# A change to a kernel

A Trainium2 kernel in raw Bass. Each change is traced through the code before it is run; then its result is given, and at the end why.

## The inputs

From the reference program:

~~~python
kernel_name = 'mk_flamingo_gated_d2_seqx_r8_9a86ac'
~~~

The reference program's inputs, by name, type and shape:

~~~text
x: float32 [4, 256, 256]
ctx_512: float32 [4, 256, 64]
g_xattn: float32 [2]
g_ffn: float32 [2]
L0_xattn_W0: float32 [8, 64, 32]
L0_xattn_a_self0: float32 [8, 32]
L0_xattn_a_neigh0: float32 [8, 32]
L0_xattn_b0: float32 [8, 32]
L0_xattn_W1: float32 [8, 256, 32]
L0_xattn_a_self1: float32 [8, 32]
L0_xattn_a_neigh1: float32 [8, 32]
L0_xattn_b1: float32 [8, 32]
L0_ffn_gate_w: float32 [704, 256]
L0_ffn_up_w: float32 [704, 256]
L0_ffn_down_w: float32 [256, 704]
L0_ffn_gate_s: float32 [704]
L0_ffn_up_s: float32 [704]
L0_ffn_down_s: float32 [256]
L1_xattn_Wq: float32 [64, 64]
L1_xattn_Wk: float32 [64, 64]
L1_xattn_gamma_raw: float32 []
L1_ffn_gate_w: float32 [8, 256]
L1_ffn_w1: float32 [8, 512, 256]
L1_ffn_w2: float32 [8, 256, 512]
L1_ffn_w3: float32 [8, 512, 256]
~~~

## The kernel

This version passes the check below. Parts that the changes do not touch are left out, as marked.

~~~python
from contextlib import ExitStack
import concourse.bass as bass
from concourse import mybir
F32, I32, U32, BF16 = mybir.dt.float32, mybir.dt.int32, mybir.dt.uint32, mybir.dt.bfloat16
ALU = mybir.AluOpType
ACT = mybir.ActivationFunctionType
AX = mybir.AxisListType
P = 128
B, N, C = 4, 256, 256
T = B * N // P
D = 64
H, FO = 8, 32
WX = H * FO + 2 * H
INTER = 704
IT = -(-INTER // P)
# ... lines 16 to 21 stand in the diff
PAIRS_MIN, PAIRS_MAX = SLOTS // P // 2, (NB - 1) // 2
PAD = 4096
HT = T // 2
# ... lines 25 to 28 left out
def rows(ap):
# ... lines 30 to 33 left out
    return flat.rearrange("(a n) -> a n", a=1).to_broadcast([P, n])
def build(nc, x_in, ctx_in, ctxT_in, g_xattn, g_ffn, gamma, w0_in, w0T_in, b0_in, w1_in, w1T_in, a_in, b1_in,
          gw_in, uw_in, dw_in, gs_in, us_in, ds_in, wq_in, wk_in, rg_in, e1_in, e3_in, e2_in,
          out, force_general=False):
    xn3_dram = nc.dram_tensor("xn3_rows", [B * N, C], F32, kind="Internal").ap()
    ctx = ExitStack()
    with ctx:
        def sb(name, shape, dt=F32):
            return ctx.enter_context(nc.sbuf_tensor(name, shape, dt))
        def sem(name):
            return ctx.enter_context(nc.semaphore(name))
        PS = ctx.enter_context(nc.psum_tensor("PS", [P, 8, 512], F32))
        ident = sb("ident", [P, P])
        ones = sb("ones", [P, P])
        before = sb("before", [P, P])
# ... lines 49 to 79 left out
        at = (7 * 1024, 3 * 1024)
        mask = [e1[:, a:a + 1024].rearrange("p (t c) -> p t c", t=HT) for a in (7 * 1024, 4 * 1024)]
        hot = [e3[:, a:a + 1024].rearrange("p (t c) -> p t c", t=HT) for a in at]
        hotT = [e2[:, a:a + 1024].rearrange("p (b m c) -> p b m c", b=2, m=2) for a in at]
# ... lines 84 to 94 left out
        hT = sb("hT", [P, IT, HN])
        w0T = wbuf[:, 0, 0:2 * D].rearrange("p (k n) -> p k n", k=2)
        avec = wbuf[:, 0, 2 * D:2 * D + 4 * 2 * H].rearrange("p (l k n) -> p l k n", l=2, k=2)
        w1T = wbuf[:, 1, :].rearrange("p (k n) -> p k n", k=2)
        z = [zb, zc]
# ... lines 100 to 106 stand in the diff
        veps = sb("veps", [P, HT])
        rstd = sb("rstd", [P, HT])
        top = sb("top", [P, HT, 8])
        lead = sb("lead", [P, 2, HT])
# ... lines 111 to 117 stand in the diff
        gEa = h0T[0][:, 0, :].rearrange("p (a n) -> p a n", a=2)
        gEb = h0T[0][:, 1, :].rearrange("p (a n) -> p a n", a=2)
        gnm = sb("gnm", [P, 2])
# ... lines 121 to 135 left out
        nb = sb("nb", [P, E, E])
        nblk = sb("nblk", [P, E])
        incl = sb("incl", [P, E])
# ... lines 139 to 144 stand in the diff
        run = sb("run", [P, E, T])
        same_e = sb("same_e", [P, E, T])
        slf = sb("slf", [P, 2 * T])
        sli = sb("sli", [P, 2 * T], I32)
        sji = sb("sji", [P, 2 * T], I32)
        spi = sb("spi", [P, 2 * T], I32)
# ... lines 151 to 176 left out
        consts = sem("consts")
# ... lines 178 to 184 left out
        qk_done = sem("qk_done")
        qk_copied = sem("qk_copied")
# ... lines 187 to 192 stand in the diff
        wa_done = sem("wa_done")
        wa_copied = sem("wa_copied")
# ... lines 195 to 217 left out
        xnT_copied = sem("xnT_copied")
# ... lines 219 to 250 left out
        hhT_copied = sem("hhT_copied")
        y_done = sem("y_done")
# ... lines 253 to 275 stand in the diff
        order = lambda names: {stage: n for n, stage in enumerate(s for s in SCHEDULE if s[0] in names)}
        LN = order(("pick", "norm_ffn", "attn_stats", "moe_stats"))
        XT = order(("turn_ffn", "turn_moe"))
# ... lines 279 to 281 left out
        def pairs_in_use(engine):
            engine.wait_ge(blocks_ready, 1)
            return engine.value_load(blocks[0:1, 1:2], min_val=PAIRS_MIN, max_val=PAIRS_MAX)
        block = ctx.enter_context(nc.Block())
        @block.sync
        def _(sp):
# ... lines 288 to 297 left out
            for w, src in ((gw, gw_in), (uw, uw_in)):
                sp.dma_start(w[:, :, :], src.rearrange("(k p) n -> p k n", p=P)).then_inc(ffn_loaded, 16)
            for v, src in ((gs, gs_in), (us, us_in)):
                sp.dma_start(v[:, :], src).then_inc(ffn_loaded, 16)
# ... lines 302 to 306 left out
            def load_expert(e):
                for w, src in ((e1, e1_in), (e3, e3_in), (e2, e2_in)):
                    sp.dma_start(w[:, e * 1024:(e + 1) * 1024], src[e]).then_inc(experts_loaded, 16)
# ... lines 310 to 314 left out
            for p, (t, n) in enumerate(PARTS):
# ... lines 316 to 322 left out
                sp.wait_ge(xn_ready, XT["turn_moe", p] + 1)
# ... lines 324 to 328 left out
        def _(pool):
            done = [0]
            def own(ins):
                done[0] += 1
                ins.then_inc(pool_done, 1)
                pool.wait_ge(pool_done, done[0])
            pool.memset(ones[:, :], 1.0).then_inc(consts, 1)
            pool.memset(nhalf[:, :], -0.5).then_inc(consts, 1)
            pool.memset(one8[:, :], 1.0).then_inc(consts, 1)
            own(pool.memset(ident[:, :], 0.0))
            pool.affine_select(out=ident[:, :], in_=ident[:, :], compare_op=ALU.not_equal, fill=1.0,
                               base=0, pattern=[[-1, P]], channel_multiplier=1).then_inc(consts, 1)
            own(pool.memset(before[:, :], 1.0))
            pool.affine_select(out=before[:, :], in_=before[:, :], compare_op=ALU.is_gt, fill=0.0,
                               base=0, pattern=[[1, P]], channel_multiplier=-1).then_inc(consts, 1)
            small = dict(allow_small_or_imprecise_dtypes=True)
            pool.iota(iota_p[:, :], [[1, P]], base=0, channel_multiplier=0, **small).then_inc(consts, 1)
            pool.iota(iota_e[:, :], [[1, E]], base=0, channel_multiplier=0, **small).then_inc(consts, 1)
            pool.iota(iota_q[:, :], [[P, E]], base=0, channel_multiplier=0, **small).then_inc(consts, 1)
            pool.iota(iota_b[:, :], [[1, NL]], base=0, channel_multiplier=0, **small).then_inc(consts, 1)
            own(pool.memset(same_e[:, :, :], 1.0))
            pool.memset(same_e[:, :, 0], 0.0).then_inc(consts, 1)
            pool.iota(token[:, 0, :], [[0, 2], [1, T]], base=1, channel_multiplier=0, **small).then_inc(consts, 1)
# ... lines 352 to 358 stand in the diff
                                   nhalf[:, 0:tiles], ALU.pow).then_inc(rstd_ready, 1)
            def gather(j, q):
                pool.tensor_copy(gidx[q][:, :], idsu[:, bass.ds(j, 1)]).then_inc(gidx_set, 1)
                pool.wait_ge(gidx_set, j + 1)
                pool.sem_inc(pool_passed)
                pool.indirect_dma_start(
                    out=xg[q], out_offset=None, in_=xn3_dram,
                    in_offset=bass.IndirectOffsetOnAxis(ap=gidx[q][:, 0:1], axis=0),
                    bounds_check=bound, oob_is_err=False).then_inc(gathered[q], 16)
            def scatter(j, q):
                pool.tensor_copy(sidx[q][:, :], idsu[:, bass.ds(j, 1)]).then_inc(sidx_set, 1)
# ... lines 370 to 372 left out
                pool.indirect_dma_start(
                    out=out, out_offset=bass.IndirectOffsetOnAxis(ap=sidx[q][:, 0:1], axis=0),
                    in_=yv[q], in_offset=None,
                    bounds_check=bound, oob_is_err=False, compute_op=ALU.add).then_inc(scattered[q], 16)
            bound = pool.to_reg(B * N - 1)
# ... lines 378 to 385 left out
            def pair(i, first=False):
# ... lines 387 to 407 left out
        def _(act):
# ... lines 409 to 420 left out
            def queries(h):
# ... lines 422 to 427 left out
            def sims(h):
                for q in range(4):
                    act.wait_ge(sim_done, q + 1)
                    act.activation(sim[:, 2 * q:2 * q + 2, :], PS[:, q, :].rearrange("p (a n) -> p a n", a=2),
                                   copy, scale=1.0 / 16.0).then_inc(sim_copied, 1)
            def logits(h):
                act.wait_ge(wa_done, 1)
                act.activation(w0x[:, H * FO:WX], PS[0:D, 0, 0:2 * H], copy)
                act.activation(w1x[:, :, H * FO:WX], PS[:, 0, 2 * H:6 * H].rearrange("p (k n) -> p k n", k=2),
                               copy).then_inc(wa_copied, 1)
# ... lines 438 to 445 stand in the diff
            def graph_hot(h):
                for b in range(2):
# ... lines 448 to 450 left out
            def graph_first(h):
                act.wait_ge(g0_done, h + 1)
                act.activation(g0T[h][:, :], PS[0:D, BANK[h], :], copy).then_inc(g0_copied, 1)
            def graph_hidden(h):
                act.wait_ge(gat_loaded, 16 * 4)
                act.wait_ge(h0_done, h + 1)
                for k in range(2):
                    ins = act.activation(z[h][:, k * HN:(k + 1) * HN], PS[:, BANK[h] + k, :], ACT.Exp, bias=b0[:, k:k + 1])
                ins.then_inc(h0_exp, 1)
            def graph_feat(h):
# ... lines 461 to 463 left out
            def graph_out(h):
                act.wait_ge(out1_done, h + 1)
                act.activation(z[h][:, :], PS[:, BANK[h]:BANK[h] + 2, :].rearrange("p b n -> p (b n)"), ACT.Exp).then_inc(out1_exp, 1)
            def general_path(h):
                sem_g = general[h]
                with act.Fori(0, 2) as b:
                    start = b * BATCH_STEPS + 1
                    for at in (PRE_STEPS, PRE_STEPS + H * HEAD_STEPS + MID_STEPS):
                        with act.Fori(0, H) as hd:
                            act.wait_ge(sem_g, start + hd * HEAD_STEPS + (at + 6))
                            act.activation(gEa[:, 0, :], gEb[:, 0, :], ACT.Exp, bias=gnm[:, 0:1],
                                           accum_out=gsum[:, 0:1])
                            act.activation(gEa[:, 1, :], gEb[:, 1, :], ACT.Exp, bias=gnm[:, 1:2],
                                           accum_out=gsum[:, 1:2]).then_inc(sem_g, 1)
                        act.wait_ge(sem_g, start + (at + H * HEAD_STEPS + 2))
                        act.activation(gEb[:, :, :], gEa[:, :, :], ACT.Exp).then_inc(sem_g, 1)
                act.wait_ge(sem_g, 1 + 2 * BATCH_STEPS)
            def graph_check(h):
                act.wait_ge(flag_ready, h + 1)
                r = act.value_load(flag[0:1, h:h + 1], min_val=0, max_val=1)
                with act.If(r):
                    general_path(h)
            def turn_ffn(h):
                act.wait_ge(xnT_done, XT["turn_ffn", h] + 1)
                act.activation(xnT[:, h, :, :], PS[:, 6:8, :], copy).then_inc(xnT_copied, 1)
            def turn_moe(p):
                t, n = PARTS[p]
                bank, at = TURN_BANK[p], (t % HT) * P
                act.wait_ge(xnT_done, XT["turn_moe", p] + 1)
                act.wait_ge(ffn_u_done, IT * (t // HT + 1))
                act.activation(xnT[:, t // HT, :, at:at + n * P], PS[:, bank:bank + 2, 0:n * P], copy)\
                   .then_inc(xnT_copied, 1)
            def ffn_up(h, it):
                n = h * IT + it
                M = min(P, INTER - it * P)
                act.wait_ge(ffn_g_done, n + 1)
                if n == 0:
                    act.wait_ge(scales_ready, 1)
                if n >= 2:
# ... lines 503 to 509 stand in the diff
                if name in steps:
                    steps[name](*at)
# ... lines 512 to 525 left out
            def scale_y(j, q):
                act.wait_ge(y_done, j + 1)
                act.wait_ge(coef_ready, 1)
                act.activation(yv[q], PS[:, 6 + q, 0:C], copy,
                               scale=coef[:, bass.ds(j, 1)]).then_inc(y_scaled, 1)
# ... lines 531 to 533 left out
            def pair(i, first=False):
# ... lines 535 to 554 left out
        def _(dve):
            done = [0]
            def own(ins):
                done[0] += 1
                ins.then_inc(dve_done, 1)
                dve.wait_ge(dve_done, done[0])
            def mark(ins):
                done[0] += 1
                ins.then_inc(dve_done, 1)
                return done[0]
            def after(n):
                dve.wait_ge(dve_done, n)
            def stats(src, tiles=HT, at=0):
                for i in range(tiles):
                    ins = dve.bn_stats(stat[:, at + i, :], src[:, i, :])
                own(ins)
                for i in range(tiles):
                    ins = dve.bn_aggr(mv[:, at + i, :], stat[:, at + i, :])
                own(ins)
                dve.tensor_scalar(veps[:, at:at + tiles], mv[:, at:at + tiles, 1], EPS, None, ALU.add)\
                   .then_inc(var_ready, 1)
# ... lines 576 to 624 stand in the diff
                dve.wait_ge(x_loaded[h], 16)
                stats(half(x, h))
                deviations(LN["pick", h])
                for i in range(HT):
                    ins = dve.tensor_scalar(mask[h][:, i, :], x[:, h * HT + i, :], mv[:, i, 0:1],
                                            rstd[:, i:i + 1], ALU.subtract, ALU.mult)
                own(ins)
                flat = mask[h].rearrange("p a b -> p (a b)")
                own(dve.tensor_scalar(flat, flat, 1.0, BIG, ALU.subtract, ALU.mult))
# ... lines 634 to 636 left out
                for i in range(HT):
                    ins = dve.tensor_scalar(hot[h][:, i, :], mask[h][:, i, :], top[:, i, 0:1], None, ALU.is_ge)
# ... lines 639 to 641 left out
                dve.tensor_tensor(lead[:, 1, :], top[:, :, 0], top[:, :, 1], ALU.subtract)
                own(dve.tensor_scalar(lead[:, 0, :], lead[:, 0, :], ULPS, LEAD, ALU.mult, ALU.add))
                own(dve.tensor_tensor(good[:, h, 0:HT], lead[:, 1, :], lead[:, 0, :], ALU.is_gt))
            def scales(h):
# ... lines 646 to 654 left out
            def hidden_elu(h):
                dve.wait_ge(h0_exp, h + 1)
                own(dve.tensor_scalar(z[h][:, :], z[h][:, :], 1.0, 1.0, ALU.min, ALU.subtract))
                for k in range(2):
                    ins = dve.scalar_tensor_tensor(out=h0T[h][:, k, :], in0=PS[:, BANK[h] + k, :],
                                                   scalar=b0[:, k:k + 1], in1=z[h][:, k * HN:(k + 1) * HN], op0=ALU.add, op1=ALU.max)
                ins.then_inc(h0_ready, 1)
            def graph_feat(h):
# ... lines 663 to 673 left out
                dve.tensor_scalar(gmin[:, h, 1:2], gmin[:, h, 0:1], -1.0, 1.0 if not force_general else 2.0,
                                  ALU.mult, ALU.add).then_inc(good_ready, 1)
            def graph_elu(h):
# ... lines 677 to 680 left out
            def add_graph(h):
                xh = half(xr, h).rearrange("p t c -> p (t c)")
                dve.scalar_tensor_tensor(out=xh, in0=z[h][:, :], scalar=tg[:, 0:1], in1=xh,
                                         op0=ALU.mult, op1=ALU.add).then_inc(graph_over, 1)
                dve.wait_ge(graph_over, h + 1)
            def general_path(h):
                g = general[h]
                dve.memset(gnm[:, :], 0.0).then_inc(g, 1)
                def step(at, ins):
                    ins.then_inc(g, 1)
                def heads(start, at, b):
                    with dve.Fori(0, H) as hd:
# ... lines 693 to 707 left out
                        dve.tensor_tensor(gEb[:, :, :].rearrange("p a b -> p (a b)"),
                                          gEb[:, :, :].rearrange("p a b -> p (a b)"),
                                          mask[h].rearrange("p a b -> p (a b)")[:, bass.ds(b * (2 * N), 2 * N)],
                                          ALU.add).then_inc(g, 1)
                        dve.wait_ge(g, k + 5)
                        dve.tensor_reduce(gnm[:, :], gEb[:, :, :], AX.X, ALU.max, negate=True).then_inc(g, 1)
# ... lines 714 to 722 left out
                with dve.Fori(0, 2) as b:
                    start = b * BATCH_STEPS + 1
                    dve.wait_ge(g, start)
                    dve.tensor_copy(gctxT[:, :], ctxT[:, bass.ds(b * N + h * HN, N)]).then_inc(g, 1)
# ... lines 727 to 736 left out
                    dve.tensor_scalar(gEa[:, :, :], gEb[:, :, :], -1.0, None, ALU.add).then_inc(g, 1)
                    dve.wait_ge(g, k + 4)
                    for m in range(2):
                        ins = dve.scalar_tensor_tensor(out=gout[:, m, :], in0=PS[:, 6, m * N:(m + 1) * N],
# ... lines 741 to 748 left out
                    dve.tensor_tensor(gout[:, :, :], gout[:, :, :], b1[:, :].unsqueeze(1).to_broadcast([P, 2, C]),
                                      ALU.add).then_inc(g, 1)
# ... lines 751 to 753 left out
                    dve.tensor_scalar(gEa[:, :, :], gEb[:, :, :], -1.0, None, ALU.add).then_inc(g, 1)
# ... lines 755 to 758 left out
            def graph_check(h):
                dve.wait_ge(bad_counted, h + 1)
                dve.tensor_scalar(flag[:, h:h + 1], PS[:, 3, 0:1], 1.0, None, ALU.min).then_inc(flag_ready, 1)
# ... lines 762 to 771 left out
            def norm_ffn(h):
# ... lines 773 to 777 left out
            def ffn_up(h, it):
# ... lines 779 to 786 left out
                dve.scalar_tensor_tensor(out=hT[0:M, it, :], in0=wbuf[0:M, n % 2, :], scalar=cgu[0:M, it:it + 1],
                                         in1=PS[0:M, 2 + n % 2, :], op0=ALU.mult, op1=ALU.mult)\
                   .then_inc(ffn_h_ready, 1)
            def ffn_down(p):
# ... lines 791 to 795 left out
                dve.tensor_tensor(y.rearrange("p (t c) -> p t c", t=n),
                                  PS[:, bank:bank + n // 2, :].rearrange("p b (t c) -> p (b t) c", t=2),
                                  dsr[:, :].unsqueeze(1).to_broadcast([P, n, C]), ALU.mult).then_inc(down_read, 1)
                dve.wait_ge(down_read, p + 1)
                own(dve.tensor_tensor(xp, xp, y, ALU.add))
            def attn_stats(p):
                t, n = PARTS[p]
# ... lines 803 to 810 stand in the diff
                dve.scalar_tensor_tensor(out=rs[:, 1, 0:n], in0=mv[:, cols, 0], scalar=-1.0, in1=rs[:, 0, 0:n],
                                         op0=ALU.mult, op1=ALU.mult)
                own(dve.tensor_scalar(rs[:, 2, 0:n], rs[:, 0, 0:n], 1.0, None, ALU.add))
                for i in range(n):
                    ins = dve.tensor_scalar(xr[:, t + i, :], xr[:, t + i, :], rs[:, 2, i:i + 1],
                                            rs[:, 1, i:i + 1], ALU.mult, ALU.add)
# ... lines 817 to 820 left out
                dve.scalar_tensor_tensor(out=xp, in0=PS[:, bank:bank + n // 2, :].rearrange("p b c -> p (b c)"),
                                         scalar=cc[:, 3:4], in1=xp, op0=ALU.mult, op1=ALU.add)\
# ... lines 823 to 827 left out
            def norm_moe(p):
                t, n = PARTS[p]
                if p == 0:
                    dve.wait_ge(xnT_done, XT["turn_ffn", 1] + 1)
                else:
                    dve.wait_ge(rows_stored, 16)
                    dve.wait_ge(xnT_done, XT["turn_moe", 0] + 1)
                deviations(LN["moe_stats", p])
                normalise(t, n).then_inc(xn_ready, 1)
            def choices(p):
# ... lines 838 to 843 left out
                    ins = dve.max(out=mx8[:, t, :], in_=sc[:, t, :])
                own(ins)
# ... lines 846 to 852 stand in the diff
            for stage in SCHEDULE:
                name, *at = stage
                if name in steps:
                    steps[name](*at)
                search(FILL.get(stage, 0))
            own(dve.tensor_copy(idxf[:, :, :], ix8[:, :, 0:2]))
            by_choice = lambda ap: ap.rearrange("p t k -> p k t").unsqueeze(3).to_broadcast([P, 2, T, E])
            flat4 = lambda a: a[:, :, :, :].rearrange("p k t e -> p (k t e)")
            both = lambda a: a.unsqueeze(1).to_broadcast([P, 2, T, E])
            for k in range(2):
                ins = dve.tensor_tensor(O[:, k], iota_e[:, :].unsqueeze(1).to_broadcast([P, T, E]),
                                        idxf[:, :, k].unsqueeze(2).to_broadcast([P, T, E]), ALU.is_equal)
            own(ins)
            dve.tensor_tensor(Os[:, :, :].rearrange("p e t -> p t e"), O[:, 0], O[:, 1], ALU.add)\
               .then_inc(onehots_ready, 1)
            for k in range(2):
                ins = dve.tensor_tensor(Dk[:, k], mx8[:, :, k].unsqueeze(2).to_broadcast([P, T, E]), sc[:, :, :],
                                        ALU.subtract)
# ... lines 871 to 890 left out
            for k in range(2):
                ins = dve.tensor_tensor(O[:, k], O[:, k], run[:, :, :].rearrange("p e t -> p t e"), ALU.mult)
# ... lines 893 to 901 left out
            for n in range(2):
                ins = dve.tensor_tensor(RH[:, 1 + n], RH[:, 0], token[:, n, :].unsqueeze(2).to_broadcast([P, 2 * T, NL]),
# ... lines 904 to 913 left out
            dve.tensor_tensor(idsu[:, :], lst[:, :], PS[:, 6, NL:2 * NL], ALU.add).then_inc(list_ready, 1)
# ... lines 915 to 917 left out
            dve.tensor_scalar(eoff[:, :], eblk[:, :], float(E - 1), 1024.0, ALU.min, ALU.mult).then_inc(eoff_ready, 1)
# ... lines 919 to 923 left out
            for k in range(2):
                ins = dve.tensor_tensor(Fk[:, k], mx8[:, :, k].unsqueeze(2).to_broadcast([P, T, E]), ab[:, :, :],
# ... lines 926 to 939 left out
            for n in range(3):
                ins = dve.tensor_tensor(RH[:, 3 + n], RH[:, 0], parts[:, n, :].unsqueeze(2).to_broadcast([P, 2 * T, NL]),
# ... lines 942 to 945 left out
            for n in range(1, 3):
                ins = dve.tensor_tensor(coef[:, :], coef[:, :], PS[:, 7, n * NL:(n + 1) * NL], ALU.add)
# ... lines 948 to 950 left out
            def gate(j, me):
                dve.wait_ge(silu_tanh, j + 1)
                dve.scalar_tensor_tensor(out=wbuf[:, me, :], in0=th[:, me, :], scalar=1.0, in1=PS[:, me, :],
                                         op0=ALU.add, op1=ALU.mult).then_inc(w_ready, 1)
# ... lines 955 to 958 left out
            def pair(i, first=False):
# ... lines 960 to 968 left out
        def _(pe):
            def queries(h):
# ... lines 971 to 975 left out
            def sims(h):
# ... lines 977 to 984 left out
            def logits(h):
                pe.wait_ge(logits_loaded, 48)
                pe.wait_ge(sim_copied, 2)
# ... lines 988 to 999 left out
            def graph_hot(h):
# ... lines 1001 to 1007 left out
            def graph_first(h):
# ... lines 1009 to 1015 left out
            def graph_hidden(h):
# ... lines 1017 to 1021 left out
            def graph_feat(h):
# ... lines 1023 to 1030 left out
            def graph_out(h):
# ... lines 1032 to 1085 left out
            def graph_check(h):
                pe.wait_ge(good_ready, h + 1)
                pe.wait_ge(sim_copied, 4)
                pe.matmul(PS[:, 3, 0:1], ones[:, :], gmin[:, h, 1:2], start=True, stop=True).then_inc(bad_counted, 1)
                if h == 1:
                    pe.wait_ge(xnT_copied, 1)
# ... lines 1092 to 1102 left out
            def turn_ffn(h):
# ... lines 1104 to 1106 left out
            def ffn_up(h, it):
                n = h * IT + it
                M = min(P, INTER - it * P)
                if n >= 2:
                    pe.wait_ge(ffn_h_ready, n - 1)
                if it == 0:
                    pe.wait_ge(xnT_copied, XT["turn_ffn", h] + 1)
                for w, bank, ready in ((gw, n % 2, ffn_g_done), (uw, 2 + n % 2, ffn_u_done)):
                    for k in range(2):
                        mm = pe.matmul(PS[0:M, bank, :], w[:, k, it * P:it * P + M], xnT[:, h, k, :],
                                       start=(k == 0), stop=(k == 1))
                    mm.then_inc(ready, 1)
            def ffn_down(p):
                t, n = PARTS[p]
                pe.wait_ge(ffn_h_ready, IT * (t // HT + 1))
                if p == 1:
                    pe.wait_ge(down_read, 1)
                for i in range(t % HT, t % HT + n):
                    for it in range(IT):
                        K = min(P, INTER - it * P)
                        mm = pe.matmul(PS[:, 4 + i // 2, (i % 2) * 256:(i % 2 + 1) * 256],
# ... lines 1128 to 1133 stand in the diff
                    pe.wait_ge(scores_read, 1)
                pe.wait_ge(a2_ready, HT * (h + 1))
                for b in range(2):
                    pe.matmul(PS[:, 6 + b, :], ident[:, :],
                              a2[:, h * HT + 2 * b:h * HT + 2 * b + 2, :].rearrange("p t n -> p (t n)"),
                              start=True, stop=False, skip_group_check=True)
                    for m in range(2):
                        for n in range(2):
                            mm = pe.matmul(PS[:, 6 + b, m * 256 + n * P:m * 256 + (n + 1) * P],
                                           a2[:, h * HT + 2 * b + n, m * P:(m + 1) * P], ident[:, :],
                                           start=False, stop=(m == 1 and n == 1), skip_group_check=True)
                mm.then_inc(a2T_done, 1)
            def turn_moe(p):
                t, n = PARTS[p]
                turn_tokens(XT["turn_moe", p], TURN_BANK[p], t % HT, n)
            def router(p):
                t, n = PARTS[p]
                pe.wait_ge(xnT_copied, XT["turn_moe", p] + 1)
                pe.wait_ge(router_loaded, 16)
                for i in range(n):
                    at = (t % HT + i) * P
                    for k in range(2):
# ... lines 1156 to 1168 stand in the diff
            pe.wait_ge(onehots_ready, 1)
            pe.wait_ge(down_read, len(PARTS))
            Os_flat = Os[:, :, :].rearrange("p e t -> p (e t)")
            pe.matmul(PS[:, 4, 0:E * T], ones[:, :], Os_flat, start=True, stop=True).then_inc(count_done, 1)
# ... lines 1173 to 1183 left out
            def turn_x(j, q):
                for k in range(2):
                    mm = pe.transpose(PS[:, 4, q * 256 + k * P:q * 256 + (k + 1) * P], xg[q][:, k * P:(k + 1) * P],
                                      ident[:, :])
                mm.then_inc(xgT_done, 1)
            def up(w, bank, q, at, ready):
                for k in range(2):
                    mm = pe.matmul(PS[:, bank + q, :], xgT[q][:, k, :], w[:, bass.ds(at + k * F, F)],
                                   start=(k == 0), stop=(k == 1))
                mm.then_inc(ready, 1)
            def turn_h(j, q):
                pe.wait_ge(gated, j + 1)
                for k in range(4):
                    mm = pe.transpose(PS[:, 5, k * P:(k + 1) * P], hh[q][:, k * P:(k + 1) * P], ident[:, :])
                mm.then_inc(hhT_done, 1)
            def down(j, q, at):
                pe.wait_ge(hhT_copied, j + 1)
                for k in range(4):
                    mm = pe.matmul(PS[:, 6 + q, 0:C], hhT[q][:, k * P:(k + 1) * P],
                                   e2[:, bass.ds(at + k * C, C)], start=(k == 0), stop=(k == 3))
                mm.then_inc(y_done, 1)
            def expert(j):
                return pe.value_load(eoff[0:1, bass.ds(j, 1)], min_val=0, max_val=(E - 1) * 1024)
            pe.wait_ge(eoff_ready, 1)
# ... lines 1208 to 1217 stand in the diff
            turn_x(1, 1)
            up(e3, 2, 0, at, up3_done)
            def pair(i, first=False):
                for q in range(2):
                    j = i * 2 + (1 + q)
                    me, other = (q + 1) % 2, q
                    at = expert(j)
# ... lines 1225 to 1227 left out
                    up(e1, 0, me, at, up1_done)
# ... lines 1229 to 1233 left out
                    up(e3, 2, me, at, up3_done)
                    last = expert(j - 1)
# ... lines 1236 to 1248 left out
_OUT = "out_0_dram"
def kernel(**inputs):
# ... lines 1251 to 1263 left out
    def expert(w, k):
        e, n, kp = w.shape
        return w.reshape(e, n, k, P).transpose(0, 3, 2, 1).reshape(e, P, k * n)
# ... lines 1267 to 1285 left out
    args = [nc.dram_tensor(k, v.shape, mybir.dt.from_np(v.dtype), kind="ExternalInput").ap()
            for k, v in arrays.items()]
    args.append(nc.dram_tensor(_OUT, [B * N, C], F32, kind="ExternalOutput").ap())
# ... lines 1289 to 1291 left out
~~~

## The check

Each version is built for the chip and then run in the instruction-level simulator with its race detector on. The run must end, and the outputs must be finite and agree with the reference within bounds. A version can fail by a data race, a semaphore race, a deadlock, NaN or inf, wrong values, a read of memory that it has not written, or a refusal by the build. The simulator fills memory that was never written with NaN and refuses most reads of bytes that still belong to an earlier tile.

## Change 1, to the kernel above

~~~diff
--- before.py
+++ after.py
@@ -16,6 +16,8 @@
 E, F = 8, 512
 TOPK = max(1, int(N * 0.3))
 ROUNDS = -(-TOPK // 8)
+GUESS, AIM, SLOPE = 0.524, TOPK - 8, 100.0
+HUGE = 2.0 ** 100
 SLOTS = 2 * B * N
 NB = SLOTS // P + E - 1
 NL = NB + 2
@@ -100,7 +102,19 @@
         sim = sb("sim", [P, T, N])
         work = sb("work", [P, 2, N])
         a2 = sb("a2", [P, T, N])
-        top8 = sb("top8", [P, 2, 8])
+        row_stat = sb("row_stat", [P, T, 6])
+        row_mv = sb("row_mv", [P, T, 2])
+        row_dev = sb("row_dev", [P, T])
+        half_power = sb("half_power", [P, T])
+        guess = sb("guess", [P, T])
+        bar = sb("bar", [P, 4, T])
+        signs = sb("signs", [P, T])
+        step = sb("step", [P, T])
+        above = sb("above", [P, T])
+        top16 = sb("top16", [P, T, 16])
+        found = sb("found", [P, 2, T])
+        iota_16 = sb("iota_16", [P, 16])
+        top8 = sb("top8", [P, 8])
         rs = sb("rs", [P, 3, HT])
         stat = sb("stat", [P, HT, 6])
         mv = sb("mv", [P, HT, 2])
@@ -111,7 +125,7 @@
         good = sb("good", [P, 2, HT + 2 * HT * 2 * H])
         gsm = sb("gsm", [P, 2 * HT * 2 * H])
         gmin = sb("gmin", [P, 2, 2])
-        flag = sb("flag", [P, 2], I32)
+        flag = sb("flag", [P, 3], I32)
         gctxT = sb("gctxT", [D, N])
         gfeat = feat[0][:, 0:2, :]
         gD = sb("gD", [P, 2, P])
@@ -139,6 +153,7 @@
         base = sb("base", [P, E])
         one8 = sb("one8", [P, E])
         ecmp = sb("ecmp", [P, NL, E])
+        which = ecmp[:, 0:T * 16 // E, :].rearrange("p a b -> p (a b)").rearrange("p (t n) -> p t n", t=T)
         eblk = sb("eblk", [P, NL])
         eoff = sb("eoff", [P, NL], I32)
         blocks = sb("blocks", [P, 2], I32)
@@ -187,6 +202,14 @@
         sim_done = sem("sim_done")
         sim_copied = sem("sim_copied")
         sig_ready = sem("sig_ready")
+        row_var_ready = sem("row_var_ready")
+        row_dev_ready = sem("row_dev_ready")
+        guess_ready = sem("guess_ready")
+        row_counted = sem("row_counted")
+        found_ready = sem("found_ready")
+        lost_counted = sem("lost_counted")
+        lost_ready = sem("lost_ready")
+        full_search = sem("full_search")
         a2_ready = sem("a2_ready")
         a2T_done = sem("a2T_done")
         x3_ready = sem("x3_ready")
@@ -253,23 +276,25 @@
         y_scaled = sem("y_scaled")
         sidx_set = sem("sidx_set")
         scattered = [sem(f"scattered{q}") for q in range(2)]
-        CONSTS = 13
+        CONSTS = 15
         BANK = (6, 4)
         WARM_UP = 12
         PARTS = ((0, HT), (HT, HT // 2), (HT + HT // 2, HT // 2))
         TURN_BANK = (6, 0, 2)
         SCHEDULE = ([("queries", 0), ("pick", 0), ("graph_hot", 0), ("pick", 1), ("graph_first", 0),
-                     ("graph_hidden", 0), ("hidden_elu", 0), ("sims", 0), ("graph_hot", 1), ("logits", 0),
-                     ("scales", 0), ("graph_first", 1), ("graph_feat", 0),
-                     ("graph_hidden", 1), ("hidden_elu", 1), ("sigmoids", 0), ("graph_out", 0), ("graph_feat", 1),
-                     ("graph_elu", 0), ("graph_out", 1),
-                     ("graph_check", 0), ("norm_ffn", 0), ("turn_ffn", 0), ("graph_elu", 1)]
-                    + [("ffn_up", 0, 0), ("graph_check", 1), ("norm_ffn", 1), ("ffn_up", 0, 1), ("ffn_up", 0, 2), ("turn_ffn", 1)]
-                    + [("ffn_up", 0, it) for it in range(3, IT)]
+                     ("graph_hidden", 0), ("hidden_elu", 0), ("sims", 0), ("graph_hot", 1), ("spread", 0),
+                     ("logits", 0),
+                     ("scales", 0), ("graph_first", 1), ("count", 0), ("graph_feat", 0), ("move", 1),
+                     ("graph_hidden", 1), ("hidden_elu", 1), ("count", 1), ("graph_out", 0),
+                     ("graph_feat", 1), ("graph_elu", 0), ("move", 2), ("graph_out", 1),
+                     ("graph_check", 0), ("norm_ffn", 0), ("turn_ffn", 0), ("graph_elu", 1), ("sigmoids", 0)]
+                    + [("ffn_up", 0, 0), ("graph_check", 1), ("norm_ffn", 1), ("ffn_up", 0, 1), ("ffn_up", 0, 2),
+                       ("turn_ffn", 1), ("ffn_up", 0, 3), ("lost", 0), ("ffn_up", 0, 4), ("ffn_up", 0, 5),
+                       ("keep", 0), ("keep", 1)]
                     + [("ffn_down", 0), ("attn_stats", 0), ("ffn_up", 1, 0), ("kept", 0), ("attn", 0),
                        ("moe_stats", 0), ("ffn_up", 1, 1), ("norm_moe", 0), ("ffn_up", 1, 2), ("turn_moe", 0),
                        ("ffn_up", 1, 3), ("router", 0), ("ffn_up", 1, 4), ("choices", 0), ("ffn_up", 1, 5)]
-                    + [("ffn_down", 1), ("attn_stats", 1), ("ffn_down", 2), ("attn_stats", 2), ("kept", 1), ("attn", 1),
+                    + [("ffn_down", 1), ("attn_stats", 1), ("kept", 1), ("ffn_down", 2), ("attn_stats", 2), ("attn", 1),
                        ("moe_stats", 1), ("attn", 2), ("moe_stats", 2), ("norm_moe", 1), ("turn_moe", 1),
                        ("norm_moe", 2), ("turn_moe", 2), ("router", 1), ("router", 2), ("choices", 1),
                        ("choices", 2)])
@@ -352,7 +377,14 @@
             pool.iota(token[:, 1, :], [[0, 2 * T]], base=0, channel_multiplier=1, **small).then_inc(consts, 1)
             pool.memset(zc[:, 0:2 * C], 0.0).then_inc(consts, 1)
             pool.wait_ge(consts, CONSTS)
+            pool.memset(half_power[:, :], 0.5).then_inc(consts, 1)
+            pool.iota(iota_16[:, :], [[1, 16]], base=0, channel_multiplier=0, **small).then_inc(consts, 1)
+            pool.wait_ge(consts, CONSTS)
             for (name, i), n in LN.items():
+                if (name, i) == ("norm_ffn", 0):
+                    pool.wait_ge(row_var_ready, 1)
+                    pool.tensor_tensor(row_dev[:, :], row_mv[:, :, 1], half_power[:, :], ALU.pow)\
+                        .then_inc(row_dev_ready, 1)
                 first, tiles = (PARTS[i][0] % HT, PARTS[i][1]) if name in ("attn_stats", "moe_stats") else (0, HT)
                 pool.wait_ge(var_ready, n + 1)
                 pool.tensor_tensor(rstd[:, first:first + tiles], veps[:, first:first + tiles],
@@ -438,8 +470,14 @@
                 act.wait_ge(st0_done, 1)
                 act.activation(st0[:, :, :], PS[:, 1, 0:T * 2 * H].rearrange("p (t n) -> p t n", t=T),
                                copy).then_inc(st0_copied, 1)
+            def count(n):
+                act.wait_ge(guess_ready, n + 1)
+                for t in range(T):
+                    ins = act.activation(a2[:, t, :], sim[:, t, :], ACT.Sign, bias=bar[:, n, t:t + 1],
+                                         accum_out=signs[:, t:t + 1])
+                ins.then_inc(row_counted, 1)
             def sigmoids(h):
-                act.wait_ge(sim_copied, 4)
+                act.wait_ge(row_counted, 2)
                 act.activation(a2[:, :, :], sim[:, :, :], ACT.Tanh, scale=0.5).then_inc(act_done, 1)
                 act.wait_ge(act_done, 1)
                 act.activation(a2[:, :, :], a2[:, :, :], copy, bias=1.0).then_inc(sig_ready, 1)
@@ -503,7 +541,7 @@
                     act.wait_ge(ffn_h_ready, n - 1)
                 act.activation(th[0:M, n % 2, :], PS[0:M, n % 2, :], ACT.Tanh,
                                scale=hgs[0:M, it:it + 1]).then_inc(ffn_tanh, 1)
-            steps = dict(queries=queries, sims=sims, logits=logits, sigmoids=sigmoids, graph_hot=graph_hot, graph_first=graph_first,
+            steps = dict(queries=queries, sims=sims, count=count, logits=logits, sigmoids=sigmoids, graph_hot=graph_hot, graph_first=graph_first,
                          graph_hidden=graph_hidden, graph_feat=graph_feat, graph_out=graph_out,
                          graph_check=graph_check, turn_ffn=turn_ffn, ffn_up=ffn_up, turn_moe=turn_moe)
             for name, *at in SCHEDULE:
@@ -576,49 +614,100 @@
             def deviations(n):
                 search(FILL.get(("deviation", n), 0))
                 dve.wait_ge(rstd_ready, n + 1)
-            FILL = {("hidden_elu", 0): 2, ("graph_feat", 0): 2, ("hidden_elu", 1): 1, ("graph_feat", 1): 1,
-                    ("graph_check", 0): 0, ("graph_check", 1): 1, ("norm_ffn", 0): 3,
-                    ("norm_ffn", 1): 1, ("ffn_down", 0): 1, ("attn", 0): 1}
-            FILL.update({("ffn_up", h, it): 1 for h in range(2) for it in range(IT)})
-            FILL.update({("ffn_up", 0, IT - 1): 7, ("ffn_up", 1, IT - 1): 7})
-            FILL.update({("deviation", n): 1 for n in range(2, 8)})
+            FILL = {("norm_ffn", 0): 2, ("graph_elu", 1): 1, ("norm_ffn", 1): 1, ("ffn_up", 0, 0): 1,
+                    ("ffn_up", 0, 1): 1, ("ffn_up", 0, 2): 1, ("ffn_up", 0, 3): 9}
             def half(t, h):
                 return t[:, h * HT:(h + 1) * HT, :]
-            def thresholds():
-                k = (TOPK - 1) % 8
+            def spread(h):
+                dve.wait_ge(sim_copied, 4)
+                for t in range(T):
+                    ins = dve.bn_stats(row_stat[:, t, :], sim[:, t, :])
+                own(ins)
+                for t in range(T):
+                    ins = dve.bn_aggr(row_mv[:, t, :], row_stat[:, t, :])
+                ins.then_inc(row_var_ready, 1)
+                dve.wait_ge(row_dev_ready, 1)
+                own(dve.scalar_tensor_tensor(out=guess[:, :], in0=row_dev[:, :], scalar=-GUESS, in1=row_mv[:, :, 0],
+                                             op0=ALU.mult, op1=ALU.subtract))
+                dve.tensor_copy(bar[:, 0, :], guess[:, :]).then_inc(guess_ready, 1)
+            def move(n):
+                dve.wait_ge(row_counted, n)
+                own(dve.tensor_scalar(step[:, :], signs[:, :], 0.5 / SLOPE, (N / 2 - AIM) / SLOPE, ALU.mult, ALU.add))
+                own(dve.tensor_tensor(step[:, :], step[:, :], row_dev[:, :], ALU.mult))
+                own(dve.tensor_tensor(guess[:, :], guess[:, :], step[:, :], ALU.subtract))
+                dve.tensor_copy(bar[:, n, :], guess[:, :]).then_inc(guess_ready, 1)
+            def below():
+                own(dve.tensor_scalar(guess[:, :], guess[:, :], -1.0, None, ALU.mult))
                 for t in range(0, T, 2):
-                    removed = [None, None]
+                    pair = ((0, t), (1, t + 1))
+                    for q, i in pair:
+                        ins = dve.tensor_scalar(work[:, q, :], sim[:, i, :], guess[:, i:i + 1], 0.0, ALU.is_ge, ALU.add,
+                                                accum_out=above[:, i:i + 1])
+                        n = mark(ins)
+                    after(n)
+                    for q, i in pair:
+                        n = mark(dve.scalar_tensor_tensor(out=work[:, q, :], in0=work[:, q, :], scalar=-HUGE,
+                                                          in1=sim[:, i, :], op0=ALU.mult, op1=ALU.add))
+                    yield
+                    after(n)
+                    for q, i in pair:
+                        n = mark(dve.max(out=top16[:, i, 0:8], in_=work[:, q, :]))
+                    after(n)
+                    for q, i in pair:
+                        n = mark(dve.match_replace(out=work[:, q, :], in_to_replace=top16[:, i, 0:8],
+                                                   in_values=work[:, q, :], imm_value=-HUGE))
+                    yield
+                    after(n)
+                    for q, i in pair:
+                        n = mark(dve.max(out=top16[:, i, 8:16], in_=work[:, q, :]))
+                    after(n)
+                own(dve.tensor_scalar(above[:, :], above[:, :], -1.0, float(TOPK - 1), ALU.mult, ALU.add))
+                own(dve.tensor_tensor(which[:, :, :], iota_16[:, :].unsqueeze(1).to_broadcast([P, T, 16]),
+                                      above[:, :].unsqueeze(2).to_broadcast([P, T, 16]), ALU.is_equal))
+                own(dve.tensor_reduce(found[:, 0, :], which[:, :, :], AX.X, ALU.add))
+                own(dve.tensor_tensor(which[:, :, :], which[:, :, :], top16[:, :, :], ALU.mult))
+                own(dve.tensor_reduce(bar[:, 3, :], which[:, :, :], AX.X, ALU.add))
+                own(dve.tensor_reduce(found[:, 1, 0:1], found[:, 0, :], AX.X, ALU.min))
+                dve.tensor_scalar(found[:, 1, 1:2], found[:, 1, 0:1], -1.0, 1.0 if not force_general else 2.0,
+                                  ALU.mult, ALU.add).then_inc(found_ready, 1)
+                yield
+            searching = below()
+            STEPS = 2 * (T // 2) + 1
+            steps_done = [0]
+            def search(n):
+                while n and steps_done[0] < STEPS:
+                    next(searching)
+                    steps_done[0] += 1
+                    n -= 1
+            def search_in_full():
+                one = 2 * ROUNDS
+                dve.memset(top8[:, :], 0.0).then_inc(full_search, 1)
+                with dve.Fori(0, T) as t:
+                    at = t * one + 1
+                    row = sim[:, :, :].rearrange("p t n -> p (t n)")[:, bass.ds(t * N, N)]
                     for r in range(ROUNDS):
-                        found = []
-                        for q in range(2):
-                            if r:
-                                after(removed[q])
-                            src = work[:, q, :] if r else sim[:, t + q, :]
-                            found.append(mark(dve.max(out=top8[:, q, :], in_=src)))
-                        for q in range(2):
-                            after(found[q])
-                            if r < ROUNDS - 1:
-                                src = work[:, q, :] if r else sim[:, t + q, :]
-                                removed[q] = mark(dve.match_replace(out=work[:, q, :], in_to_replace=top8[:, q, :],
-                                                                    in_values=src, imm_value=-3.4e38))
-                            else:
-                                if t == 0 and q == 0:
-                                    dve.wait_ge(sig_ready, 1)
-                                dve.scalar_tensor_tensor(out=a2[:, t + q, :], in0=sim[:, t + q, :],
-                                                         scalar=top8[:, q, k:k + 1], in1=a2[:, t + q, :],
-                                                         op0=ALU.is_ge, op1=ALU.mult).then_inc(a2_ready, 1)
-                        yield
-            searching = thresholds()
-            rounds_done = [0]
-            def search(n):
-                for _ in range(n):
-                    if rounds_done[0] < ROUNDS * T // 2:
-                        if rounds_done[0] == 0:
-                            dve.wait_ge(sim_copied, 4)
-                        if rounds_done[0] and rounds_done[0] % ROUNDS == 0:
-                            dve.wait_ge(a2_ready, 2 * (rounds_done[0] // ROUNDS))
-                        next(searching)
-                        rounds_done[0] += 1
+                        dve.wait_ge(full_search, at + 2 * r)
+                        dve.max(out=top8[:, :], in_=work[:, 0, :] if r else row).then_inc(full_search, 1)
+                        dve.wait_ge(full_search, at + (2 * r + 1))
+                        if r < ROUNDS - 1:
+                            dve.match_replace(out=work[:, 0, :], in_to_replace=top8[:, :],
+                                              in_values=work[:, 0, :] if r else row, imm_value=-HUGE)\
+                               .then_inc(full_search, 1)
+                    k = (TOPK - 1) % 8
+                    dve.tensor_copy(bar[:, 3, bass.ds(t, 1)], top8[:, k:k + 1]).then_inc(full_search, 1)
+                dve.wait_ge(full_search, T * one + 1)
+            def keep(h):
+                if h == 0:
+                    search(STEPS)
+                    dve.wait_ge(lost_counted, 1)
+                    dve.tensor_scalar(flag[:, 2:3], PS[:, 6, 0:1], 1.0, None, ALU.min).then_inc(lost_ready, 1)
+                    dve.wait_ge(lost_ready, 1)
+                    with dve.If(dve.value_load(flag[0:1, 2:3], min_val=0, max_val=1)):
+                        search_in_full()
+                    dve.wait_ge(sig_ready, 1)
+                for t in range(h * HT, (h + 1) * HT):
+                    dve.scalar_tensor_tensor(out=a2[:, t, :], in0=sim[:, t, :], scalar=bar[:, 3, t:t + 1],
+                                             in1=a2[:, t, :], op0=ALU.is_ge, op1=ALU.mult).then_inc(a2_ready, 1)
             def pick(h):
                 if h == 0:
                     dve.wait_ge(consts, CONSTS)
@@ -803,8 +892,6 @@
                 stats(xr[:, t:t + n, :], n, t % HT)
             def attn(p):
                 t, n = PARTS[p]
-                while rounds_done[0] < ROUNDS * HT // 2 * (t // HT + 1):
-                    search(1)
                 deviations(LN["attn_stats", p])
                 cols = slice(t % HT, t % HT + n)
                 own(dve.tensor_scalar(rs[:, 0, 0:n], rstd[:, cols], cc[:, 2:3], None, ALU.mult))
@@ -846,7 +933,7 @@
                 for t in range(t0, t0 + n):
                     ins = dve.max_index(out=ix8[:, t, :], in_max=mx8[:, t, :], in_values=sc[:, t, :])
                 own(ins)
-            steps = dict(pick=pick, scales=scales, hidden_elu=hidden_elu, graph_feat=graph_feat,
+            steps = dict(pick=pick, spread=spread, move=move, keep=keep, scales=scales, hidden_elu=hidden_elu, graph_feat=graph_feat,
                          graph_elu=graph_elu, graph_check=graph_check, norm_ffn=norm_ffn, ffn_up=ffn_up,
                          ffn_down=ffn_down, attn_stats=attn_stats, attn=attn, moe_stats=moe_stats, norm_moe=norm_moe,
                          choices=choices)
@@ -1128,6 +1215,10 @@
                                        hT[0:K, it, i * P:(i + 1) * P], dw[0:K, it, :],
                                        start=(it == 0), stop=(it == IT - 1))
                 mm.then_inc(down_done, 1)
+            def lost(h):
+                pe.wait_ge(xnT_copied, XT["turn_ffn", 1] + 1)
+                pe.wait_ge(found_ready, 1)
+                pe.matmul(PS[:, 6, 0:1], ones[:, :], found[:, 1, 1:2], start=True, stop=True).then_inc(lost_counted, 1)
             def kept(h):
                 pe.wait_ge(xnT_copied, XT["turn_ffn", 1] + 1)
                 if h == 1:
@@ -1156,13 +1247,15 @@
                         mm = pe.matmul(PS[:, TURN_BANK[p], i * E:(i + 1) * E], xnT[:, t // HT, k, at:at + P],
                                        rg[:, k, :], start=(k == 0), stop=(k == 1))
                 mm.then_inc(scores_done, 1)
+            def open_clock_gate(n):
+                for _ in range(n):
+                    pe.matmul(PS[:, 7, 0:P], ones[:, :], ident[:, :], start=True, stop=True)
             steps = dict(queries=queries, sims=sims, logits=logits, graph_hot=graph_hot, graph_first=graph_first,
                          graph_hidden=graph_hidden, graph_feat=graph_feat, graph_out=graph_out,
-                         graph_check=graph_check, turn_ffn=turn_ffn, ffn_up=ffn_up, ffn_down=ffn_down, kept=kept,
+                         graph_check=graph_check, turn_ffn=turn_ffn, ffn_up=ffn_up, ffn_down=ffn_down, lost=lost, kept=kept,
                          turn_moe=turn_moe, router=router)
             pe.wait_ge(consts, CONSTS)
-            for _ in range(WARM_UP):
-                pe.matmul(PS[:, 7, 0:P], ones[:, :], ident[:, :], start=True, stop=True)
+            open_clock_gate(WARM_UP)
             for name, *at in SCHEDULE:
                 if name in steps:
                     steps[name](*at)
@@ -1208,10 +1301,10 @@
             pe.wait_ge(rank_done, 1)
             pe.wait_ge(list_ready, 1)
             pe.wait_ge(experts_loaded, 16 * 3 * E)
+            at = expert(0)
             pe.wait_ge(gathered[0], 16)
             turn_x(0, 0)
             pe.wait_ge(xgT_copied, 1)
-            at = expert(0)
             up(e1, 0, 0, at, up1_done)
             block_list(1, 3, 3)
             pe.wait_ge(gathered[1], 16)
~~~

### Trace

1. Hunks in order.
- Constants: GUESS, AIM=68, SLOPE, HUGE (TOPK=76, ROUNDS=10, T=8, HT=4).
- Buffers: row_stat, row_mv, row_dev, half_power, guess, bar, signs, step, above, top16, found, iota_16; top8 loses its pair axis.
- flag grows to [P, 3].
- `which` is a view of ecmp.
- Eight semaphores are added.
- CONSTS goes from 13 to 15, and SCHEDULE is reordered with spread, count, move, lost and keep.
- Pool: a memset, an iota, a second wait on consts, and row_dev inside the LN loop.
- ScalarE: count; sigmoids waits on row_counted.
- VectorE: thresholds is replaced by spread, move, below, search_in_full and keep; attn drops its search loop; steps dict.
- TensorE: lost, using PS bank 6; open_clock_gate; `at = expert(0)` moves earlier.

2. Sizes. The new buffers take, in bytes per partition, 192+64+32+32+32+128+32+32+32+512+64+64, less 32 for top8, plus 4 for flag. That is a little over 1.1 KiB. The total cannot be formed from the printed lines. `which` takes ecmp[:, 0:16, :]; NB = 16+7 = 23 and NL = 25, so 16 rows of 8 fit, and 128 elements split as (8, 16). The view is in bounds.

3. CONSTS. The question is whether 15 increments of consts can arrive before each wait on it. The Pool program, with running values:
- ones 1, nhalf 2, one8 3
- ident's affine_select 4, before's affine_select 5 (the preceding memsets go through `own` to pool_done)
- iota_p 6, iota_e 7, iota_q 8, iota_b 9
- `pool.memset(same_e[:, :, 0], 0.0)` 10
- token row 0 11, token row 1 12
- `pool.memset(zc[:, 0:2 * C], 0.0).then_inc(consts, 1)` 13

Thirteen matches the old CONSTS exactly.

4. The next line in the hunk is unchanged context: `pool.wait_ge(consts, CONSTS)`. It is not removed, and its operand is now 15. Only after it come `pool.memset(half_power[:, :], 0.5).then_inc(consts, 1)`, `pool.iota(iota_16...).then_inc(consts, 1)` and the second wait. The hunk header, 7 lines to 14, agrees: seven lines are added and none deleted. So Pool waits for 15 with consts at 13, and increments 14 and 15 stand behind that wait in Pool's own stream.

5. Could another queue supply the two? No printed line outside the Pool block increments consts; VectorE (`dve.wait_ge(consts, CONSTS)` in pick 0) and TensorE (`pe.wait_ge(consts, CONSTS)`) only wait. An extra increment in left-out lines would also have made the old count exceed 13, against the exact match with the thirteen printed. Could Pool run the later memset past the wait? Each engine has its own instruction stream, and the Trainium skill's architecture page says engines synchronize only through semaphores; a wait in the stream holds what follows it. Pool stays there for good.

6. Spread of the stall. TensorE reaches no schedule entry, as its wait for 15 precedes the warm-up. VectorE stops in pick 0, the first entry it has work in. ScalarE then has no matmul result to read. The sync queue cannot pass `sp.wait_ge(xn_ready, ...)`. The run cannot end.

7. Remaining places, for a fault that would be met earlier, at build. The SCHEDULE walk runs `search` while building. below yields twice for each of 4 pairs, plus once: 9, equal to STEPS = 2*4+1. FILL offers 2+1+1+1+1+1+9 = 16, and the cap stops at 9, so `next` never exhausts the generator. The first FILL is after norm_ffn 0, after move 2 has been emitted, so guess is written before below negates it.

8. Operand legality. count gives ScalarE SBUF operands, a [P, 1] bias and a [P, 1] accum_out; below's accum_out and scalars are [P, 1] in SBUF. lost writes bank 6 from TensorE, and keep reads that one PSUM input on VectorE into SBUF. row_dev on Pool is SBUF only. The named forms show nothing the hardware rules refuse.

9. search_in_full counting. memset makes 1; each trip makes 10 max, 9 match_replace and 1 copy, 20 = `one`. First trip: at=1, r=0 waits 1 then 2; r=9 waits 19 then 20, and the copy gives 21, which is at for t=1. For t=7, at=141 and the end is 161, which equals the final wait of 8*20+1. Consistent.

10. row_dev ordering. On Pool it comes before LN index 2 (norm_ffn 0), after pick 0 and pick 1; VectorE emits pick 1 before spread and norm_ffn 0 after it. No cycle lies there. guess_ready reaches 1 in spread, 2 in move 1, and count 1 waits 2; signs is rewritten only after move 1 has read it. sigmoids overwrites a2 after row_counted 2. These hold.

11. Bank 6 in lost. It follows `pe.wait_ge(xnT_copied, XT["turn_ffn", 1] + 1)`, so ScalarE's read of banks 6 and 7 is done. kept 0 writes bank 6 only after `pe.wait_ge(a2_ready, HT * (h + 1))`, and a2_ready is raised in keep 0 after `dve.wait_ge(lost_ready, 1)`. Ordered.

12. The moved `at = expert(0)` sits after `pe.wait_ge(eoff_ready, 1)`, so the value is written before the load. It only changes when a register is loaded.

13. Weighing. The search redesign traces cleanly where printed. The one fault is certain on every schedule and is met near the start: Pool's kept wait asks for 15 while only 13 increments precede it. The build sees no refused operand in the printed lines, so the forecast is a hang, with Pool, TensorE and VectorE all held on consts at 13.

Verdict before the run: it deadlocks (chance of passing: 2 in 100).

### Result

The version deadlocked.

~~~text
DeadlockException: Deadlock detected!
simulate(): machine quiescent with 49 timeline(s) still parked — deadlock:
  core 0 I-132: parked on SemWait { wait: SyncWait { sync_type: semaphore, id: 110, ant_name: Some("consts"), wait_mode: sem_ge_imm, wait_value: Some(15), wait_reg: None }, receive_overhead_ns: 35 }
  core 0 I-2002: parked on SemWait { wait: SyncWait { sync_type: semaphore, id: 110, ant_name: Some("consts"), wait_mode: sem_ge_imm, wait_value: Some(15), wait_reg: None }, receive_overhead_ns: 29 }
[cut]
~~~

## Trying a fix

Steps 3 to 5 found this fault. I-132 and I-2002 are parked on `consts` with wait_value 15. The thirteen increments before Pool's first `pool.wait_ge(consts, CONSTS)` cannot release it. Removing that retained wait lets Pool issue the last two; the cut message hides the other parked timelines.

~~~diff
--- before.py
+++ after.py
@@ -377,5 +377,4 @@
             pool.iota(token[:, 1, :], [[0, 2 * T]], base=0, channel_multiplier=1, **small).then_inc(consts, 1)
             pool.memset(zc[:, 0:2 * C], 0.0).then_inc(consts, 1)
-            pool.wait_ge(consts, CONSTS)
             pool.memset(half_power[:, :], 0.5).then_inc(consts, 1)
             pool.iota(iota_16[:, :], [[1, 16]], base=0, channel_multiplier=0, **small).then_inc(consts, 1)
~~~

Pool now issues all fifteen increments before its only `consts` wait, so 15 is reachable for every queue. The constants written earlier are still covered by that wait before the LN loop, and `half_power` and `iota_16` read none of them. The remaining risk is a race or wrong value in the new search or in left-out lines that the early stall hid; the printed semaphore chains were consistent, so a pass is likely. Chance of passing: 86 in 100.

The patched version passed the check.

The run confirms that fifteen reachable increments release the `consts` waits and that the rest of the change passes the check as built; the patched version was not run on a chip. The patch cures the fault and adds no order: the constants stay covered by the wait that remains, and no part of the change is given up. The result does not show whether the branch into `search_in_full` was taken.

## Why change 1 failed

The deciding rule comes from the code: a wait cannot be met by increments that follow it in its own stream when nothing else makes them. The Trainium skill's architecture page gives each engine its own instruction stream, synchronized only through semaphores. Before the change the same wait stood with `CONSTS = 13`, which the increments ahead of it met.

On a chip. Pool would hang at the same wait too (not run).

The trace in hindsight. Steps 3 to 5 decided it, and they hold.

Step 5 rested partly on left-out lines when it excluded another incrementer of `consts`; the failing run, still parked at 15, settles that doubt. The message excerpt names no engine, so step 6's spread to VectorE and TensorE is supported by the code, not by the excerpt.

The deadlock was raised by `simulate()`, so the build had refused nothing, as steps 7 and 8 expected. The failing run says nothing about steps 9 to 12, as the stall came first. The patched version passed with that code unchanged, which agrees with them, though it does not show that the loop counted in step 9 was executed.

To carry over. When a change raises the target of a counting wait, recount the increments that can arrive while each wait using that constant is still unmet, first of all on the engine that makes them, including waits the diff leaves as context.
